# A change to a kernel

A Trainium2 kernel in raw Bass. Each change is traced through the code before it is run; then its result is given, and at the end why.

## The inputs

From the reference program:

~~~python
kernel_name = 'mk_macaron_d2_jaxref_r8_201f1c'
~~~

The reference program's inputs, by name, type and shape:

~~~text
L0_attn_hidden_states: float32 [4, 512, 256]
L0_attn_Wq: float32 [256, 1024]
L0_attn_Wk: float32 [256, 1024]
L0_attn_Wv: float32 [256, 256]
L0_attn_Wg: float32 [256, 256]
L0_attn_Wgk0: float32 [256, 16]
L0_attn_Wgk1: float32 [16, 1024]
L0_attn_bgk1: float32 [1024]
L0_attn_g_norm_w: float32 [32]
L0_attn_Wo: float32 [256, 256]
L0_ffn_gate_weight: float32 [64, 256]
L0_ffn_Wg: float32 [64, 176, 256]
L0_ffn_Wu: float32 [64, 176, 256]
L0_ffn_Wd: float32 [64, 256, 176]
L0_ffn_Sg: float32 [352, 256]
L0_ffn_Su: float32 [352, 256]
L0_ffn_Sd: float32 [256, 352]
L1_attn_W_q: float32 [256, 2048]
L1_attn_W_kv_down: float32 [256, 64]
L1_attn_W_kv_up: float32 [64, 2048]
L1_attn_W_o: float32 [2048, 256]
L1_ffn_Wr: float32 [256, 8]
L1_ffn_We: float32 [8, 256, 256]
L1_ffn_be: float32 [8, 256]
~~~

## The kernel

This version passes the check below. Parts that the changes do not touch are left out, as marked.

~~~python
from contextlib import ExitStack
import concourse.bass as bass
from concourse import mybir
ALU = mybir.AluOpType
ACT = mybir.ActivationFunctionType
AX = mybir.AxisListType.X
F32 = mybir.dt.float32
BF16 = mybir.dt.bfloat16
U32 = mybir.dt.uint32
F32R = mybir.dt.float32r
P = 128
B, T, D = 4, 512, 256
N = B * T
NT = N // P
TB = T // P
DC = D // P
EPS = 1e-5
E0, M0, TOPK, NG, TG, CAP = 64, 176, 6, 8, 3, 96
MH = 96
MHC = (0, M0 - MH)
AHEAD = 8
# ... lines 22 to 30 left out
class Steps:
    passed = None
    def __init__(self, eng, sem, step, per):
        self.eng, self.sem, self.before, self.per, self.n = eng, sem, step * per, per, 0
# ... lines 35 to 37 left out
    def settle(self, back=0):
        self.eng.wait_ge(self.sem, self.before + self.n - back)
    def settle_apart(self):
        self.settle()
        self.eng.sem_inc(self.passed, 1)
    def close(self):
        assert self.n == self.per, (self.n, self.per)
class Kit:
    def __init__(self, nc, ctx):
        self.nc, self.ctx, self.sems = nc, ctx, {}
    def sb(self, name, shape, dt=F32):
        return self.ctx.enter_context(self.nc.sbuf_tensor("sb_" + name, shape, dt))
# ... lines 50 to 53 left out
def scoped(nc, ctx):
    def sb(name, shape, dt=F32):
        return ctx.enter_context(nc.sbuf_tensor("sb_" + name, shape, dt))
# ... lines 57 to 65 left out
def row_stats(dve, k):
    done = k.sem("row_stats_steps")
    first = 2 * NT * k.norms
    for n in range(NT):
        dve.bn_stats(k.row_raw[:, n, :], k.X[:, n, :]).then_inc(done, 1)
    for n in range(NT):
        dve.wait_ge(done, first + n + 1)
# ... lines 73 to 80 left out
def layernorm(dve, k, n, out, ready):
    dve.tensor_scalar(out, k.X[:, n, :], k.row_mv[:, n, 0:1], k.row_rstd[:, bass.ds(n, 1)],
                      ALU.subtract, ALU.mult).then_inc(ready, 1)
# ... lines 84 to 156 left out
def dense_experts(nc, k, r, store=None, combine=None):
    stats_done, rstd_ready = k.sem("d_stats_steps"), k.sem("d_rstd_ready")
    xn_ready, xT_raw, xT_ready = k.sem("d_xn_ready"), k.sem("d_xT_psum_ready"), k.sem("d_xT_ready")
# ... lines 160 to 167 left out
    with ExitStack() as ctx:
        sb, ps = scoped(nc, ctx)
        we = [sb(f"d{r}_we_{part}", [P, DC, E1, D], F32R) for part in ("high", "low")]
# ... lines 171 to 175 left out
        xT = [sb(f"d{r}_xT{u}", [P, DC, P]) for u in range(2)]
        xTs = [[sb(f"d{r}_xT_{part}{u}", [P, DC, P], F32R) for part in ("high", "low")] for u in range(2)]
# ... lines 178 to 190 left out
        if combine is not None:
# ... lines 192 to 199 left out
        def live(n):
            return not isinstance(n, int) or n < NT
        def tiles(eng, body):
            with eng.Fori(0, NT // 2 - 2) as i:
                for u in range(2):
                    body(i * 2 + u, u)
            for n in range(NT - 4, NT):
                body(n, n % 2)
        @block.tensor
        def _(pe):
            pe.wait_ge(k.sem("w1_loaded"), 16 * 3)
            def transposed(n, u):
# ... lines 212 to 217 left out
                ins.then_inc(xT_raw, 1)
            def logits(n, u):
                g = n + r * NT
                pe.wait_ge(xT_ready, g + 2)
                for c in range(DC):
                    ins = pe.matmul(ps_r[:, :], xT[u][:, c, :], k.wr1[:, c, :], start=(c == 0), stop=(c == DC - 1))
                ins.then_inc(logits_ready, 1)
            def pair(n, u, j):
# ... lines 226 to 228 left out
                for xpart, wpart in ((0, 0), (0, 1), (1, 0)):
                    for c in range(DC):
                        ins = pe.matmul(ps_e[j][:, :, :], xTs[u][xpart][:, c, :], we[wpart][:, c, 2 * j:2 * j + 2, :],
# ... lines 232 to 256 left out
        def _(act):
            def copies(n, u):
                g = n + r * NT
                act.wait_ge(xT_raw, g + 1)
                act.activation(xT[u][:, :, :], ps_x[:, :, :], ACT.Copy).then_inc(xT_ready, 1)
                act.activation(xTs[u][0][:, :, :], ps_x[:, :, :], ACT.Copy).then_inc(high_ready, 1)
# ... lines 263 to 274 left out
            def tile(n, u):
# ... lines 276 to 279 left out
                act.activation(gateT[:, :], ps_g[:, :], ACT.Copy).then_inc(gateT_ready, 1)
# ... lines 281 to 286 left out
            for c in range(DC):
                act.activation(we[0][:, c, :, :], k.we1[:, c, :, :], ACT.Copy).then_inc(we_high, 1)
# ... lines 289 to 294 left out
        if combine is not None:
# ... lines 296 to 301 left out
        def _(dve):
# ... lines 303 to 311 left out
            def statistics(n, u):
                g = n + r * NT
                x = k.X[:, n, :]
                if combine is not None:
# ... lines 316 to 322 left out
            def add(n, u, *which):
                if combine is not None and live(n):
                    for j in which:
                        add_row(dve, k, combine, n, u, rows, j)
            def normalise(n, u):
                g = n + r * NT
                dve.wait_ge(rstd_ready, g + 1)
                dve.tensor_scalar(xn[u][:, :], k.X[:, n, :], mv[u][:, 0:1], rstd[u][:, 0:1],
                                  ALU.subtract, ALU.mult).then_inc(xn_ready, 1)
            def leaders(n, u):
# ... lines 333 to 335 left out
                dve.tensor_tensor(xTs[u][1][:, :, :], xT[u][:, :, :], xTs[u][0][:, :, :].bitcast(F32),
                                  ALU.subtract).then_inc(low_ready, 1)
# ... lines 338 to 342 left out
                dve.tensor_tensor(gap[:, :], top[:, 1:2], top[:, 0:1], ALU.subtract).then_inc(gap_ready, 1)
# ... lines 344 to 385 left out
            def tile(n, u):
# ... lines 387 to 413 left out
                else:
                    for part in rest:
                        part()
# ... lines 417 to 426 left out
            for c in range(DC):
                dve.wait_ge(we_high, r * DC + c + 1)
                dve.tensor_tensor(we[1][:, c, :, :], k.we1[:, c, :, :], we[0][:, c, :, :].bitcast(F32),
                                  ALU.subtract).then_inc(we_low, 1)
# ... lines 431 to 435 left out
        if store is not None:
# ... lines 437 to 442 left out
def route(nc, k, r):
    raw_loaded, fold_ready, fold_free = k.sem("w_fold_loaded"), k.sem("w_fold_ready"), k.sem("w_fold_free")
    xn_ready, xT_raw, xT_ready = k.sem("r_xn_ready"), k.sem("r_xT_psum_ready"), k.sem("r_xT_ready")
# ... lines 446 to 452 left out
    gu_ready, gu_copied, silu_ready = k.sem("s_gate_up_ready"), k.sem("s_gate_up_copied"), k.sem("s_silu_ready")
# ... lines 454 to 458 left out
    with ExitStack() as ctx:
        sb, ps = scoped(nc, ctx)
        xn = [sb(f"r{r}_xn{u}", [P, D]) for u in range(4)]
        xT = [sb(f"r{r}_xT{u}", [P, DC, P]) for u in range(2)]
# ... lines 463 to 482 left out
        last = sb(f"r{r}_last", [P, E0])
# ... lines 484 to 486 left out
        high = sb(f"r{r}_high", [CAP, E0])
# ... lines 488 to 514 left out
        def live(m, lag):
            return not isinstance(m, int) or 0 <= m - lag < NT
        def steps(eng, body):
            for m in range(PEEL * G):
                body(m, m % G, m // G - 1)
            with eng.Fori(PEEL, GN) as i:
                for t in range(G):
                    body(i * G + t, t, i - 1)
            for m in range(NT, LAST + 1):
                body(m, m % G, m // G - 1)
# ... lines 525 to 527 left out
        def _(sp):
# ... lines 529 to 533 left out
            def load_experts(first, last):
                for e in range(first, last):
                    sp.dma_start(k.wgu[e][:, :, :], k.w["wgu0"][e]).then_inc(k.sem(f"e_weights_got{e}"), 16)
# ... lines 537 to 554 left out
        def _(pe):
# ... lines 556 to 563 left out
            def shared(t, q):
                qq = q + r * GN
                if group(q) and t < len(MSC):
# ... lines 567 to 575 left out
                    ins.then_inc(gu_ready, 1)
# ... lines 577 to 585 left out
            def step(m, t, q):
                gm = m + r * NT
                qq = q + r * GN
                if live(m, 1):
# ... lines 590 to 595 left out
                    ins.then_inc(xT_raw, 1)
                    pe.wait_ge(xT_ready, g + 1)
                    for c in range(DC):
                        ins = pe.matmul(ps_r[u][:, :], xT[u][:, c, :], k.gateT[:, c, :], start=(c == 0), stop=(c == DC - 1))
# ... lines 600 to 612 left out
                if isinstance(m, int) and m - 3 == NT:
                    pe.wait_ge(slots_ready, (r + 1) * NT)
                    pe.wait_ge(xnT_ready, (r + 1) * NT)
                    pe.transpose(ps_x[0:E0, 0, :], last[:, :], k.ident[:, :]).then_inc(last_steps, 1)
# ... lines 617 to 635 left out
            steps(pe, step)
        @block.scalar
        def _(act):
            row_std(act, k)
            def step(m, t, q):
                gm = m + r * NT
                qq = q + r * GN
                if live(m, 1):
                    g, u = gm - 1, (t - 1) % 2
                    act.wait_ge(xT_raw, g + 1)
                    act.activation(xT[u][:, :, :], ps_x[:, :, :], ACT.Copy).then_inc(xT_ready, 1)
                    act.activation(xnT[:, :, bass.ds((m - 1) * P, P)], ps_x[:, :, :], ACT.Copy).then_inc(xnT_ready, 1)
# ... lines 648 to 652 left out
                if group(q) and t < len(MSC):
                    rows = MSC[t][1]
                    act.wait_ge(gu_ready, qq * 3 + (t + 1))
                    if t == 0:
                        act.wait_ge(down_ready, qq + 1)
                    act.activation(sgate[0:rows, t, :], ps_s[0][0:rows, :], ACT.Copy)
                    act.activation(sup[0:rows, t, :], ps_s[1][0:rows, :], ACT.Copy).then_inc(gu_copied, 1)
# ... lines 660 to 663 left out
                if folds(m):
                    act.wait_ge(fold_ready, fold_at[m] + 1)
                    if m in absorb_at:
                        c, h0 = absorb_at[m]
                        act.activation(k.absorb[:, c, h0 * LAT:(h0 + 8) * LAT], ps_f[:, :], ACT.Copy,
                                       scale=DH ** -0.5).then_inc(fold_free, 1)
                    else:
                        act.activation(k.mix[:, mix_at[m]:mix_at[m] + 2, :], ps_f[:, :].rearrange("p (a d) -> p a d", d=D),
                                       ACT.Copy).then_inc(fold_free, 1)
            steps(act, step)
        @block.gpsimd
        def _(pool):
            def step(m, t, q):
                gm = m + r * NT
                qq = q + r * GN
                if live(m, 4):
# ... lines 680 to 682 left out
                    for part in range(2):
                        pool.tensor_tensor(hot_tok[u][:, :, part, :], hot[u][:, :, :],
                                           spread(k.token_part[:, part, bass.ds(m - 4, 1)], 1, E0)
# ... lines 686 to 690 left out
            steps(pool, step)
        @block.vector
        def _(dve):
            dve.wait_ge(k.sem("x_loaded"), 16)
            row_stats(dve, k)
            dve.memset(last[:, :], 0.0).then_inc(begin_ready, 1)
            dve.memset(k.member_sum[:, 1, :], 0.0).then_inc(begin_ready, 1)
            dve.wait_ge(begin_ready, k.zeroed)
            def step(m, t, q):
                gm = m + r * NT
                qq = q + r * GN
                def normalised():
                    if live(m, 0):
                        dve.wait_ge(xn_stored[t], (gm + (4 - t)) * 4)
                        if not isinstance(m, int) or m > 3 or r > 0:
                            dve.wait_ge(xT_raw, gm - 3)
# ... lines 707 to 753 left out
                        slots()
                    hidden()
                    shared_added()
                    return
                u = (t - 1) % 2
                g = gm - 3
                s = Steps(dve, k.sem("r_steps"), g, 15)
                before = live(m, 4)
                dve.wait_ge(exp_ready, g + 1)
                s.mark(dve.reciprocal(rsum[:, :], esum[:, :]))
                if before:
                    positions()
                s.settle()
                s.mark(dve.tensor_scalar(score[:, :], ex[:, :], rsum[:, 0:1], None, ALU.mult))
                if before:
                    positions_k()
                s.settle()
                s.mark(dve.tensor_reduce(gmax[:, :], score[:, :].rearrange("p (g e) -> p g e", g=NG), AX, ALU.max))
                if before:
                    slots_capped()
                s.settle_apart()
                s.mark(dve.max(gtop[:, :], gmax[:, :]))
                if before:
                    slots()
                s.settle_apart()
                s.mark(dve.max_index(gtop_i[:, :], gtop[:, :], gmax[:, :]))
                normalised()
                s.settle()
                s.mark(dve.tensor_copy(gtop_f[:, :], gtop_i[:, 0:TG]))
                s.settle()
                s.mark(dve.tensor_tensor(ghot[:, :, :], repeat(k.iota64[:, 0:NG], TG, NG),
                                         spread(gtop_f[:, :], TG, NG), ALU.is_equal))
                s.settle()
                s.mark(dve.tensor_reduce(gmask[:, :], ghot[:, :, :].rearrange("p k g -> p g k"), AX, ALU.add))
                s.settle()
                s.mark(dve.tensor_tensor(masked[:, :].rearrange("p (g e) -> p g e", g=NG),
                                         score[:, :].rearrange("p (g e) -> p g e", g=NG),
                                         spread(gmask[:, :], NG, E0 // NG), ALU.mult))
                s.settle_apart()
                s.mark(dve.max(top[:, :], masked[:, :]))
                row_max()
                s.settle_apart()
                s.mark(dve.max_index(top_i[:, :], top[:, :], masked[:, :]))
                dve.tensor_scalar(k.weight[:, m - 3, :], top[:, 0:TOPK], 0.5, None, ALU.mult)
                if before:
                    dve.wait_ge(slots_ready, g)
                dve.wait_ge(onehot_free, g + 1)
                s.settle()
                s.mark(dve.tensor_copy(top_f[:, :], top_i[:, 0:TOPK]))
                s.settle()
                s.mark(dve.tensor_tensor(hot[u][:, :, :], repeat(k.iota64[:, :], TOPK, E0),
                                         spread(top_f[:, :], TOPK, E0), ALU.is_equal))
                s.settle()
                with nc.allow_low_precision(reason="sums of zeros and ones up to 16 are exact"):
                    dve.tensor_reduce(member[u][:, :], hot[u][:, :, :].rearrange("p k e -> p e k"), AX,
                                      ALU.add).then_inc(member_ready, 1)
                    dve.wait_ge(member_ready, g + 1)
                    s.mark(dve.tensor_tensor(k.member_sum[:, u, :], k.member_sum[:, 1 - u, :], member[u][:, :], ALU.add))
                s.mark(dve.scalar_tensor_tensor(out=last[:, :], in0=member[u][:, :], scalar=k.token1[:, bass.ds(m - 3, 1)],
                                                in1=last[:, :], op0=ALU.mult, op1=ALU.max))
                hidden()
                shared_added()
                s.settle()
                s.close()
            row_rstd(dve, k)
            for m in range(PEEL * G):
                step(m, m % G, m // G - 1)
            with dve.Fori(PEEL, GN) as i:
                for t in range(G):
                    step(i * G + t, t, i - 1)
            for m in range(NT, LAST + 1):
                step(m, m % G, m // G - 1)
                if m - 3 == NT:
                    dve.wait_ge(last_steps, 5 * r + 1)
                    dve.tensor_reduce(last_col[:, :], ps_x[0:E0, 0, :], AX, ALU.max).then_inc(last_steps, 1)
                    dve.wait_ge(last_steps, 5 * r + 2)
                    dve.tensor_scalar(k.last_slot[:, CAP - 1:CAP], last_col[:, :], -1.0, 0.0, ALU.add,
                                      ALU.max).then_inc(last_steps, 1)
                    dve.wait_ge(last_steps, 5 * r + 4)
                    dve.tensor_copy(high[:, :], kept_table[:, E0:2 * E0]).then_inc(last_steps, 1)
                    dve.wait_ge(last_steps, 5 * r + 5)
                    dve.tensor_tensor(k.table[:, :], high[:, :], kept_table[:, 0:E0], ALU.add)
    k.norms += 1
def pipelined(eng, body, first, last, unroll):
    rounds = (last + 1 - first) // unroll
    for s in range(first):
        body(s, s % unroll)
    assert first % unroll == 0
    with eng.Fori(0, rounds) as i:
        for u in range(unroll):
            body(i * unroll + (first + u), u)
    for s in range(first + rounds * unroll, last + 1):
# ... lines 846 to 851 stand in the diff
    w_got = [k.sem(f"e_weights_got{u}") for u in range(U)]
    xT_raw, xT_ready = k.sem("e_xT_psum_ready"), k.sem("e_xT_ready")
    gu_ready, act_ready, h_ready = k.sem("e_gate_up_ready"), k.sem("e_silu_ready"), k.sem("e_hidden_ready")
    hT_raw, hT_ready = k.sem("e_hT_psum_ready"), k.sem("e_hT_ready")
    dn_ready, y_ready = k.sem("e_down_ready"), k.sem("e_y_ready")
    y_stored = [k.sem(f"e_y_stored{u}") for u in range(2)]
    with ExitStack() as ctx:
        sb, ps = scoped(nc, ctx)
# ... lines 860 to 866 stand in the diff
        hT = [sb(f"e{r}_hT{u}", [MH, 2, CAP]) for u in range(2)]
        y = [sb(f"e{r}_y{u}", [CAP, D]) for u in range(2)]
        ps_x = [ps(f"e{r}_ps_x{u}", [P, DC, CAP]) for u in range(2)]
        ps_gu = [ps(f"e{r}_ps_gu{u}", [CAP, 2 * M0]) for u in range(2)]
        ps_h = [ps(f"e{r}_ps_h{u}", [MH, 2, CAP]) for u in range(2)]
        ps_y = [ps(f"e{r}_ps_y{u}", [CAP, D]) for u in range(2)]
        block = ctx.enter_context(nc.Block())
        last = E0 - 1 + LAG
        def later(s, n):
            return not isinstance(s, int) or s >= n or r > 0
        def live(s, lag):
            return not isinstance(s, int) or 0 <= s - lag < E0
        @block.sync
        def _(sp):
            def load(e, u):
                g = e + r * E0
                sp.wait_ge(gu_ready, g - (U - 1))
                sp.dma_start(wgu[u][:, :, :], k.w["wgu0"][e]).then_inc(w_got[u], 16)
                sp.wait_ge(dn_ready, g - (U - 1))
                sp.dma_start(wdn[u][:, :, :], k.w["wdn0"][e]).then_inc(w_got[u], 16)
            with sp.Fori(1, E0 // U) as i:
                for u in range(U):
                    load(i * U + u, u)
        @block.gpsimd
        def _(pool):
            for u in range(4):
                pool.wait_ge(k.sem(f"r_xn_stored{u}"), 16 * ((r + 1) * NT // 4 + 1))
            def gather(e, u):
                g = e + r * E0
                if later(e, GA):
                    pool.wait_ge(xT_raw, g - (GA - 1))
                pool_copy(pool, k, index[u][:, :], k.table[:, bass.ds(e, 1)]).then_inc(staged, 1)
                pool.wait_ge(staged, g + 1)
                pool.sem_inc(k.sem("passed"), 1)
                pool.indirect_dma_start(x[u][:, :], None, k.xn_rows[:, :],
                                        bass.IndirectOffsetOnAxis(ap=index[u][:, 0:1], axis=0)).then_inc(got[u], 16)
            pipelined(pool, gather, GA, E0 - 1, GA)
        @block.tensor
        def _(pe):
            def step(s, u):
                g = s + r * E0
                if live(s, 0):
                    v = u % 2
                    a = u % GA
                    pe.wait_ge(got[a], (g + (GA - a)) * (16 // GA))
                    if later(s, 2):
                        pe.wait_ge(xT_ready, g - 1)
                    for c in range(DC):
                        ins = pe.transpose(ps_x[v][:, c, :], x[a][:, c * P:(c + 1) * P], k.ident[0:CAP, 0:CAP])
                    ins.then_inc(xT_raw, 1)
                if live(s, 1):
                    v = (u - 1) % 2
                    pe.wait_ge(xT_ready, g)
                    pe.wait_ge(w_got[(u - 1) % U], (g - 1 + (U - (u - 1) % U)) * (32 // U))
                    if later(s, 3):
                        pe.wait_ge(h_ready, g - 2)
# ... lines 923 to 929 stand in the diff
                    v = u % 2
                    pe.wait_ge(h_ready, g - 1)
                    if later(s, 4):
                        pe.wait_ge(hT_ready, g - 3)
                    for c in range(2):
                        ins = pe.transpose(ps_h[v][:, c, :], h[v][:, MHC[c]:MHC[c] + MH], k.ident[0:CAP, 0:CAP])
                    ins.then_inc(hT_raw, 1)
                if live(s, 3):
                    v = (u - 1) % 2
                    pe.wait_ge(hT_ready, g - 2)
                    if later(s, 5):
                        pe.wait_ge(y_ready, g - 4)
                    for c in range(2):
                        ins = pe.matmul(ps_y[v][:, :], hT[v][:, c, :], wdn[(u - 3) % U][:, c, :],
                                        start=(c == 0), stop=(c == 1))
                    ins.then_inc(dn_ready, 1)
# ... lines 946 to 960 stand in the diff
                    act.wait_ge(gu_ready, g)
                    if later(s, 3):
                        act.wait_ge(h_ready, g - 2)
                    act.activation(sg[v][:, :], ps_gu[v][:, 0:M0], ACT.Silu).then_inc(act_ready, 1)
                if live(s, 3):
                    v = (u - 1) % 2
                    act.wait_ge(dn_ready, g - 2)
                    if later(s, 5):
                        act.wait_ge(y_stored[v], (g - (3 + v)) * 8)
                    act.activation(y[v][:, :], ps_y[v][:, :], ACT.Copy).then_inc(y_ready, 1)
# ... lines 971 to 988 stand in the diff
                if live(s, 1):
                    v = (u - 1) % 2
                    dve.wait_ge(act_ready, g)
                    if later(s, 3):
                        dve.wait_ge(hT_raw, g - 2)
                    dve.tensor_tensor(h[v][:, :], sg[v][:, :], ps_gu[v][:, M0:2 * M0], ALU.mult).then_inc(h_ready, 1)
                if live(s, 2):
                    v = u % 2
                    dve.wait_ge(hT_raw, g - 1)
# ... lines 998 to 1003 stand in the diff
    g = n + r * NT
    pool.wait_ge(k.sem("c_rows_used"), g + 1)
    pool_copy(pool, k, at[u][:, :], k.slot[:, n, :]).then_inc(staged, 1)
    pool.wait_ge(staged, g + 1)
    pool.sem_inc(k.sem("passed"), 1)
    for j in range(TOPK):
        pool.indirect_dma_start(rows[u][j][:, :], None, k.slot_rows[:, :],
                                bass.IndirectOffsetOnAxis(ap=at[u][:, j:j + 1], axis=0))\
            .then_inc(k.sem(f"c_rows_got{u}"), 16)
def add_row(dve, k, r, n, u, rows, j):
    g = n + r * NT
    x = k.X[:, n, :]
    added = k.sem("c_rows_added")
    if j == 0:
        dve.wait_ge(k.sem(f"c_rows_got{u}"), (g + (2 - u)) * (8 * TOPK))
    else:
        dve.wait_ge(added, g * TOPK + j)
    dve.scalar_tensor_tensor(out=x, in0=rows[u][j][:, :], scalar=k.weight[:, n, j:j + 1],
                             in1=x, op0=ALU.mult, op1=ALU.add).then_inc(added, 1)
def rows_all_added(dve, k, r, n):
    dve.wait_ge(k.sem("c_rows_added"), (n + r * NT) * TOPK + TOPK)
    dve.sem_inc(k.sem("c_rows_used"), 1)
def linear_attention(nc, k):
    stats_done, lnv_ready, rstd_ready = k.sem("g_stats_steps"), k.sem("g_ln_var_ready"), k.sem("g_rstd_ready")
    A = 3
    HG = H0 // 2
    MID = SUB // 2 - 1
    VW = H0 * DV
    xn_ready, abs_ready, soft_ready = k.sem("g_xn_ready"), k.sem("g_abs_ready"), k.sem("g_softplus_ready")
    cen_ready, edge_ready = k.sem("g_centred_ready"), k.sem("g_edges_ready")
    up_ready, down_ready = k.sem("g_exp_up_ready"), k.sem("g_exp_down_ready")
    sig_ready, v_ready, gw_ready = k.sem("g_sigmoid_ready"), k.sem("g_values_ready"), k.sem("g_gate_ready")
    act_steps, ln_steps, dve_steps, gate_steps, pool_steps = (k.sem("g_exp_steps"), k.sem("g_ln_steps"),
                                                              k.sem("g_state_steps"), k.sem("g_gate_steps"),
                                                              k.sem("g_gw_steps"))
    at_ready, at_masked = k.sem("g_scores_ready"), k.sem("g_scores_masked")
    sm_ready, kv_ready, kv_used = k.sem("g_state_ready"), k.sem("g_kv_ready"), k.sem("g_kv_used")
    o_ready, o_copied, sq_ready, on_ready = (k.sem("g_o_ready"), k.sem("g_o_copied"), k.sem("g_squares_ready"),
                                             k.sem("g_normed_ready"))
    out_ready, out_used = k.sem("g_out_ready"), k.sem("g_out_used")
    ms_ready, rms_ready = k.sem("g_mean_square_ready"), k.sem("g_rms_ready")
    edges_taken = k.sem("g_edges_taken")
    a_ready = [k.sem(f"g_bank_ready{a}") for a in range(A)]
    a_free = [k.sem(f"g_bank_free{a}") for a in range(A)]
    tr, low_unit, vg_units = [("tr", j) for j in range(TB)], [("low", 0)], [("vg", j) for j in range(TB)]
    z, qu, ku = ([(name, h) for h in range(H0)] for name in ("z", "q", "k"))
    kt = [[("kt", j, half) for half in range(2)] for j in range(TB)]
    oo = [("o", j) for j in range(TB)]
    stage_first = tr + low_unit + z + vg_units + qu + ku
    stage_round = (kt[0] + tr + low_unit + z[0:HG] + kt[1] + z[HG:] + oo[0:1] + vg_units[0:2] + kt[2] + vg_units[2:]
                   + oo[1:2] + kt[3] + oo[2:3] + qu[0:3] + oo[3:4] + qu[3:] + ku)
    stage_last = kt[0] + kt[1] + oo[0:1] + kt[2] + oo[1:2] + kt[3] + oo[2:4]
    for stage in (stage_first, stage_round, stage_last):
        assert len(stage) % A == 0
    def stage_at(order, base):
        return {key: m for m, key in enumerate(order)}, base
    first_uses, round_uses = len(stage_first) // A, len(stage_round) // A
    FIRST = stage_at(stage_first, 0)
    FINAL = stage_at(stage_last, first_uses + (B - 1) * round_uses)
    with ExitStack() as ctx:
        sb, ps = scoped(nc, ctx)
        xn = [sb(f"g_xn{j}", [P, D]) for j in range(TB)]
        xT = sb("g_xT", [P, DC, T])
        low = sb("g_low", [P, T])
        zm = sb("g_zm", [P, H0, T])
        za = sb("g_za", [P, H0, T])
        qp = sb("g_qp", [P, H0, T])
        kp = sb("g_kp", [P, H0, T])
        mid = sb("g_mid", [P, H0, NSUB])
        e_mid, e_all, e_mid_next, e_all_next, e_rest = (sb(f"g_e_{n}", [P, H0, NSUB])
                                                        for n in ("mid", "all", "mid_next", "all_next", "rest"))
        vg = sb("g_vg", [P, TB, 2 * VW])
        sig = sb("g_sig", [P, TB, VW])
        v = sb("g_v", [P, TB, VW])
        gw = sb("g_gw", [P, TB, VW])
        rows = [[sb(f"c0_rows{u}_{j}", [P, D]) for j in range(TOPK)] for u in range(2)]
        at = [sb(f"c0_at{u}", [P, TOPK], U32) for u in range(2)]
        raw = sb("g_raw", [P, TB, 6])
        mv = sb("g_mv", [P, TB, 2])
        ln_var = sb("g_ln_var", [P, TB])
        rstd = sb("g_rstd", [P, TB])
# ... lines 1085 to 1106 left out
        def emptied(eng, stage, key):
            m = stage[0][key]
            eng.wait_ge(a_free[m % A], stage[1] + (m // A + 2))
        def use(eng, stage, key):
            m = stage[0][key]
            eng.wait_ge(a_ready[m % A], stage[1] + (m // A + 1))
# ... lines 1113 to 1115 left out
        def rounds(eng, body):
            with eng.Fori(0, B - 2) as b:
                body(b, stage_at(stage_round, b * round_uses + first_uses))
            body(B - 2, stage_at(stage_round, (B - 2) * round_uses + first_uses))
# ... lines 1120 to 1122 left out
        def _(pe):
# ... lines 1124 to 1137 left out
            def low_rank(stage):
                for j in range(TB):
                    emptied(pe, stage, ("tr", j))
                to = take(stage, ("low", 0))
                for c in range(DC):
                    ins = pe.matmul(to[:, :], k.wgk0[:, c, :], xT[:, c, :], start=(c == 0), stop=(c == DC - 1))
                given(ins, stage, ("low", 0))
            def gates(stage, heads):
                emptied(pe, stage, ("low", 0))
                for h in heads:
                    to = take(stage, ("z", h))
                    given(pe.matmul(to[:, :], k.wgk1[:, h * DK:(h + 1) * DK], low[:, :], start=True, stop=True),
# ... lines 1150 to 1153 left out
            def values_gates(stage, tiles):
                for j in tiles:
                    to = take(stage, ("vg", j))
                    for c in range(DC):
                        ins = pe.matmul(to[:, :], xT[:, c, j * P:(j + 1) * P], k.wvg[:, c, :],
                                        start=(c == 0), stop=(c == DC - 1))
                    given(ins, stage, ("vg", j))
            def projected(stage, name, weights, heads):
                for h in heads:
                    to = take(stage, (name, h))
                    for c in range(DC):
                        ins = pe.matmul(to[:, :], weights[:, c, h * DK:(h + 1) * DK], xT[:, c, :],
# ... lines 1166 to 1237 left out
            rounds(pe, one_round)
# ... lines 1239 to 1241 left out
        def _(act):
# ... lines 1243 to 1251 left out
            def xT_copies(stage):
                for j in range(TB):
                    src = use(act, stage, ("tr", j))
                    act.activation(xT[:, :, j * P:(j + 1) * P], src[:, 0:D].rearrange("p (c t) -> p c t", c=DC),
                                   ACT.Copy).then_inc(freed(stage, ("tr", j)), 1)
            def low_copy(stage):
                src = use(act, stage, ("low", 0))
                act.activation(low[:, :], src[:, :], ACT.Copy).then_inc(freed(stage, ("low", 0)), 1)
# ... lines 1260 to 1264 left out
            def exps(b, half):
                part = za[:, half * HG:(half + 1) * HG, :]
                act.wait_ge(abs_ready, b * 2 + (half + 1))
                act.activation(part, part, ACT.Exp, scale=-1.0).then_inc(act_steps, 1)
            def lns(b, half):
                part = za[:, half * HG:(half + 1) * HG, :]
                act.wait_ge(act_steps, b * 2 + (half + 1))
                act.activation(part, part, ACT.Ln, bias=1.0).then_inc(soft_ready, 1)
            def vg_copies(stage, tiles):
                for j in tiles:
                    src = use(act, stage, ("vg", j))
                    act.activation(sig[:, j, :], src[:, VW:2 * VW], ACT.Exp, scale=-1.0)
                    act.activation(vg[:, j, :], src[:, :], ACT.Copy).then_inc(freed(stage, ("vg", j)), 1)
# ... lines 1278 to 1293 left out
            def kT_copies(stage, j):
                for half in range(2):
                    src = use(act, stage, ("kt", j, half))
                    act.activation(kT[:, half * HG:(half + 1) * HG, :],
                                   src[:, :].rearrange("p (h d) -> p h d", h=HG), ACT.Copy)\
                       .then_inc(freed(stage, ("kt", j, half)), 1)
            def o_copy(b, j):
                act.wait_ge(o_ready, b * TB + (j + 1))
                act.activation(o[j % 2][:, :, :], ps_o[:, :, :], ACT.Copy).then_inc(o_copied, 1)
            def oT_copy(stage, j):
                src = use(act, stage, ("o", j))
                act.activation(oT[:, :, :], src[:, 0:D].rearrange("p (c t) -> p c t", c=2),
                               ACT.Copy).then_inc(freed(stage, ("o", j)), 1)
# ... lines 1307 to 1356 left out
            rounds(act, one_round)
# ... lines 1358 to 1360 left out
        def _(pool):
# ... lines 1362 to 1398 left out
            rounds(pool, one_round)
            squares(B - 1, lambda j: None)
        @block.vector
        def _(dve):
# ... lines 1403 to 1417 left out
            def prepared(b, m):
                if exists(b):
                    j, part = m // 4, m % 4
                    if part < 3:
                        for row in (2 * part, 2 * part + 1):
# ... lines 1423 to 1426 left out
            def normalise(b):
                dve.wait_ge(rstd_ready, b + 1)
                for j in range(TB):
                    dve.tensor_scalar(xn[j][:, :], k.X[:, b * TB + j, :], mv[:, j, 0:1], rstd[:, j:j + 1],
                                      ALU.subtract, ALU.mult).then_inc(xn_ready, 1)
# ... lines 1432 to 1438 left out
            def log_gates(b, half):
# ... lines 1440 to 1442 left out
                s.mark(dve.scalar_tensor_tensor(out=zm[:, hs, :], in0=zm[:, hs, :], scalar=0.0, in1=za[:, hs, :],
                                                op0=ALU.min, op1=ALU.subtract))
# ... lines 1445 to 1452 left out
                for h in range(half * HG, (half + 1) * HG):
                    ins = dve.tensor_tensor(za[:, h, :].rearrange("p (c s) -> p c s", s=SUB),
                                            zm[:, h, :].rearrange("p (c s) -> p c s", s=SUB),
                                            over(mid[:, h, :], SUB), ALU.subtract)
                ins.then_inc(cen_ready, 1)
            def scale(b, stage, name, first, last):
                assert 4 * TB == 2 * H0
                dst, dec, by = (qp, zm, DK ** -0.5) if name == "q" else (kp, za, 1.0)
                for h in range(first, last):
# ... lines 1462 to 1536 left out
            rounds(dve, one_round)
# ... lines 1538 to 1540 left out
def latent_attention(nc, k):
# ... lines 1542 to 1562 left out
    with ExitStack() as ctx:
        sb, ps = scoped(nc, ctx)
        xn = [sb(f"m_xn{u}", [P, D]) for u in range(2)]
        xT = sb("m_xT", [P, DC, T])
        latT = [sb(f"m_latT_{part}", [P, T], F32R) for part in ("high", "low")]
# ... lines 1568 to 1581 left out
        def live(m, lag):
            return not isinstance(m, int) or 0 <= m - lag < NU
# ... lines 1584 to 1586 left out
        def steps(eng, body):
            for m in range(U2):
                body(m, m, 0)
            with eng.Fori(1, NU // U2) as i:
                for u in range(U2):
                    body(i * U2 + u, u, i)
            for m in range(NU, LAST + 1):
                body(m, m - NU, NU // U2)
# ... lines 1595 to 1600 left out
        def _(pe):
            pe.wait_ge(k.sem("w1_loaded"), 16 * 3)
            with pe.Fori(0, B) as b:
# ... lines 1604 to 1615 left out
                for c in range(DC):
                    ins = pe.matmul(to[:, :], k.wkv1[:, c, :], xT[:, c, :], start=(c == 0), stop=(c == DC - 1))
                ins.then_inc(bank_ready[LATT % 2], 1)
                to = take(LATK)
                for j in range(TB):
                    for c in range(DC):
                        ins = pe.matmul(to[:, j * LAT:(j + 1) * LAT], xT[:, c, j * P:(j + 1) * P], k.wkv1[:, c, 0:LAT],
                                        start=(c == 0), stop=(c == DC - 1))
                ins.then_inc(bank_ready[LATK % 2], 1)
                for p in range(PAIRS):
                    to = take(Q + p)
                    for c in range(DC):
                        ins = pe.matmul(to[:, :], k.absorb[:, c, p * P:(p + 1) * P], xT[:, c, :],
                                        start=(c == 0), stop=(c == DC - 1))
                    ins.then_inc(bank_ready[(Q + p) % 2], 1)
                def step(m, u, i):
# ... lines 1632 to 1647 left out
                    for part in range(UP):
                        pair = pair_at(m, u, i, VLAG + part)
                        if pair is None:
                            continue
                        par = place(u, VLAG + part)[0]
                        half, t = part // TB, part % TB
                        queries = slice(half * (T // 2), (half + 1) * (T // 2))
                        if part == 0:
# ... lines 1656 to 1660 left out
                        if part == UP - 1:
                            ins.then_inc(v_ready, 1)
                steps(pe, step)
# ... lines 1664 to 1672 left out
        def _(act):
            row_std(act, k)
            with act.Fori(0, B) as b:
# ... lines 1676 to 1678 left out
                for j in range(TB):
                    act.activation(xT[:, :, j * P:(j + 1) * P], use(TR + j)[:, 0:D].rearrange("p (c t) -> p c t", c=DC),
                                   ACT.Copy).then_inc(bank_free[j % 2], 1)
                act.activation(latT[0][:, :], use(LATT), ACT.Copy).then_inc(high_ready, 1)
                act.activation(lat[:, :, :], use(LATK)[:, 0:TB * LAT].rearrange("p (t l) -> p t l", l=LAT),
                               ACT.Copy).then_inc(bank_free[LATK % 2], 1)
                for p in range(PAIRS):
                    src = use(Q + p)
                    act.activation(qa[0:LAT, 2 * p, :], src[0:LAT, :], ACT.Copy)
                    act.activation(qa[LAT:P, 2 * p + 1, :], src[LAT:P, :], ACT.Copy).then_inc(high_ready, 1)
                def step(m, u, i):
                    g = b * NU + m
                    if live(m, TLAG):
                        par, tile, hh = place(u, TLAG)
                        act.wait_ge(pT_raw, g - (TLAG - 1))
                        act.activation(pT[par][:, hh, :, tile * P:(tile + 1) * P], ps_p[(u - TLAG) % 2][:, :, :],
                                       ACT.Copy).then_inc(pT_ready, 1)
# ... lines 1696 to 1700 left out
                    if pair is not None:
                        act.wait_ge(v_ready, b * PAIRS + pair + 1)
                        act.activation(oT[:, pair, :], ps_v[place(u, OLAG)[0]][:, :], ACT.Copy).then_inc(o_copied, 1)
                steps(act, step)
# ... lines 1705 to 1727 left out
        def _(dve):
            row_stats(dve, k)
            row_rstd(dve, k)
            with dve.Fori(0, B) as b:
# ... lines 1732 to 1736 left out
                dve.tensor_tensor(latT[1][:, :], bank[LATT % 2], latT[0][:, :].bitcast(F32),
                                  ALU.subtract).then_inc(bank_free[LATT % 2], 1)
                for p in range(PAIRS):
                    src = bank[(Q + p) % 2]
                    dve.wait_ge(high_ready, b * (PAIRS + 1) + (p + 2))
                    dve.tensor_tensor(qa[LAT:P, 2 * p, :], src[0:LAT, :], qa[0:LAT, 2 * p, :].bitcast(F32), ALU.subtract)
                    dve.tensor_tensor(qa[0:LAT, 2 * p + 1, :], src[LAT:P, :], qa[LAT:P, 2 * p + 1, :].bitcast(F32),
                                      ALU.subtract).then_inc(bank_free[(Q + p) % 2], 1)
                def step(m, u, i):
# ... lines 1746 to 1757 left out
                steps(dve, step)
# ... lines 1759 to 1763 left out
def expert_layer(nc, k, r):
    with ExitStack() as ctx:
        k.wgu = [ctx.enter_context(nc.sbuf_tensor(f"e{r}_wgu{u}", [P, DC, 2 * M0], F32)) for u in range(AHEAD)]
# ... lines 1767 to 1839 left out
def arrange(a):
# ... lines 1841 to 1845 left out
    down_chunks[:, 2 * MH - M0:, 1] = down[:, MH:M0]
    gu = np.concatenate([a["L0_ffn_Wg"].transpose(0, 2, 1), a["L0_ffn_Wu"].transpose(0, 2, 1)], axis=2)
    return {
# ... lines 1849 to 1860 left out
        "wgu0": c(gu.reshape(E0, DC, P, 2 * M0).transpose(0, 2, 1, 3)),
# ... lines 1862 to 1876 left out
~~~

## The check

Each version is built for the chip and then run in the instruction-level simulator with its race detector on. The run must end, and the outputs must be finite and agree with the reference within bounds. A version can fail by a data race, a semaphore race, a deadlock, NaN or inf, wrong values, a read of memory that it has not written, or a refusal by the build. The simulator fills memory that was never written with NaN and refuses most reads of bytes that still belong to an earlier tile. The race detector takes semaphore waits and drains, with what follows from them, as order. Queue order serves between TensorE's matmuls and transposes, except in the row-tile case below; on another engine it does not order a compute instruction's write after an earlier compute instruction's read, whatever the distance. It also counts as data races, when nothing orders them, two engines on one PSUM bank and 32-partition quadrant, reads included; two matmuls from different row tiles of one tiling mode into one bank and quadrant; and two Pool instructions in which different Q7 cores both read or both write the same 16 partitions, the cores being counted from each operand's start partition. A wait on an engine's compute instruction covers its earlier compute instructions. Most reads of SBUF or PSUM bytes last written under another tensor's name are refused, padding included.

## Change 1, to the kernel above

~~~diff
--- before.py
+++ after.py
@@ -846,6 +846,7 @@
         body(s, s % unroll)
 def routed_experts(nc, k, r):
     x_high, w_high, w_low = k.sem("e_xT_high_ready"), k.sem("e_weights_high_ready"), k.sem("e_weights_low_ready")
+    WA = 4
     U, GA, LAG = AHEAD, 4, 3
     staged = k.sem("e_index_staged")
     got = [k.sem(f"e_tokens_got{u}") for u in range(GA)]
@@ -860,7 +861,7 @@
         index = [sb(f"e{r}_index{u}", [CAP, 1], U32) for u in range(GA)]
         x = [sb(f"e{r}_x{u}", [CAP, D]) for u in range(GA)]
         xT = [[sb(f"e{r}_xT_{part}{u}", [P, DC, CAP], F32R) for part in ("high", "low")] for u in range(2)]
-        ws = [[sb(f"e{r}_wgu_{part}{u}", [P, DC, 2 * M0], F32R) for part in ("high", "low")] for u in range(2)]
+        ws = [[sb(f"e{r}_wgu_{part}{u}", [P, DC, 2 * M0], F32R) for part in ("high", "low")] for u in range(WA)]
         wgu, wdn = k.wgu, k.wdn
         sg = [sb(f"e{r}_sg{u}", [CAP, M0]) for u in range(2)]
         h = [sb(f"e{r}_h{u}", [CAP, M0]) for u in range(2)]
@@ -923,7 +924,7 @@
                     pe.wait_ge(w_low, g)
                     products = [(xpart, wpart, c) for xpart, wpart in ((0, 0), (0, 1), (1, 0)) for c in range(DC)]
                     for n, (xpart, wpart, c) in enumerate(products):
-                        ins = pe.matmul(ps_gu[v][:, :], xT[v][xpart][:, c, :], ws[v][wpart][:, c, :],
+                        ins = pe.matmul(ps_gu[v][:, :], xT[v][xpart][:, c, :], ws[(u - 1) % WA][wpart][:, c, :],
                                         start=(n == 0), stop=(n == len(products) - 1))
                     ins.then_inc(gu_ready, 1)
                 if live(s, 2):
@@ -946,15 +947,19 @@
             pipelined(pe, step, U, last, U)
         @block.scalar
         def _(act):
+            def split(e, u):
+                g = e + r * E0
+                act.wait_ge(w_got[u % U], (g + (U - u % U)) * (32 // U))
+                if later(e, WA):
+                    act.wait_ge(gu_ready, g - (WA - 1))
+                act.activation(ws[u % WA][0][:, :, :], wgu[u % U][:, :, :], ACT.Copy).then_inc(w_high, 1)
             def step(s, u):
                 g = s + r * E0
                 if live(s, 0):
                     v = u % 2
-                    act.wait_ge(w_got[u % U], (g + (U - u % U)) * (32 // U))
+                    act.wait_ge(xT_raw, g + 1)
                     if later(s, 2):
                         act.wait_ge(gu_ready, g - 1)
-                    act.activation(ws[v][0][:, :, :], wgu[u % U][:, :, :], ACT.Copy).then_inc(w_high, 1)
-                    act.wait_ge(xT_raw, g + 1)
                     act.activation(xT[v][0][:, :, :], ps_x[v][:, :, :], ACT.Copy).then_inc(x_high, 1)
                 if live(s, 1):
                     v = (u - 1) % 2
@@ -971,18 +976,22 @@
                     act.wait_ge(y_ready, g - 2)
                     act.dma_start(k.slot_rows.rearrange("(e c) d -> e c d", c=CAP)[s - 3], y[v][:, :])\
                        .then_inc(y_stored[v], 16)
+                if live(s, -1):
+                    split(s + 1, u + 1)
+            split(0, 0)
             pipelined(act, step, U, last, U)
             for v in range(2):
                 act.wait_ge(y_stored[v], 16 * ((r + 1) * E0 // 2))
         @block.vector
         def _(dve):
+            def split(e, u):
+                dve.wait_ge(w_high, e + (r * E0 + 1))
+                dve.tensor_tensor(ws[u % WA][1][:, :, :], wgu[u % U][:, :, :], ws[u % WA][0][:, :, :].bitcast(F32),
+                                  ALU.subtract).then_inc(w_low, 1)
             def step(s, u):
                 g = s + r * E0
                 if live(s, 0):
                     v = u % 2
-                    dve.wait_ge(w_high, g + 1)
-                    dve.tensor_tensor(ws[v][1][:, :, :], wgu[u % U][:, :, :], ws[v][0][:, :, :].bitcast(F32),
-                                      ALU.subtract).then_inc(w_low, 1)
                     dve.wait_ge(x_high, g + 1)
                     dve.tensor_tensor(xT[v][1][:, :, :], ps_x[v][:, :, :], xT[v][0][:, :, :].bitcast(F32),
                                       ALU.subtract).then_inc(xT_ready, 1)
@@ -998,6 +1007,9 @@
                     if later(s, 4):
                         dve.wait_ge(dn_ready, g - 3)
                     dve.tensor_copy(hT[v][:, :, :], ps_h[v][:, :, :]).then_inc(hT_ready, 1)
+                if live(s, -1):
+                    split(s + 1, u + 1)
+            split(0, 0)
             pipelined(dve, step, U, last, U)
 def gather_tile(pool, k, r, n, u, rows, at):
     staged = k.sem("c_slots_staged")
~~~

### Trace

1. Hunks in order.
   - Hunk 1 adds `WA = 4`.
   - Hunk 2 makes `ws` four pairs instead of two, names `e{r}_wgu_high0..3` and `low0..3`, each [128, 2, 352] F32R.
   - Hunk 3 moves the PE read from `ws[v]` to `ws[(u - 1) % WA]`.
   - Hunk 4 adds `split(e, u)` on ACT: it waits on `w_got` and `gu_ready`, writes `ws[u % WA][0]` and increments `w_high`. The weight copy leaves `step`, and the `xT_raw` wait moves up.
   - Hunk 5 ends each ACT step with `if live(s, -1): split(s + 1, u + 1)` and calls `split(0, 0)` before `pipelined`. On DVE it adds the matching `split` and removes the subtraction of weights from `step`.
   - Hunk 6 ends the DVE step the same way.

2. Space. Each added tensor takes 2 * 352 * 4 = 2816 bytes per partition, and four are added, which makes 11264 bytes. The other tensors live at that point are partly in lines left out, so the total cannot be formed. This leaves a small residual risk of a refusal.

3. Do slot indices agree? Expert e is written at `u % WA` with u + 1 passed for s + 1.
   - In the loop s = 8i' + u with 8 divisible by 4, so (u + 1) % 4 = (s + 1) % 4.
   - PE at step s multiplies expert s - 1 in slot (u - 1) % 4. For u = 0 Python gives 3, and s - 1 = 7 mod 8 is slot 3.
   - `wgu[u % U]` with u + 1 = 8 gives 0, the right buffer for s + 1 = 16.
   - The indices agree. The operands keep their former kinds: ACT copies SBUF fp32 to F32R, and DVE subtracts SBUF from SBUF.

4. Is a `ws` slot rewritten while in use? Expert 4 reuses slot 0. ACT waits `gu_ready, g - (WA - 1)` = 1, so expert 0's products are complete. PE waited `w_low, g` before those products, so DVE's read of `ws[0][0]` and write of `ws[0][1]` for expert 0 are also complete. DVE's new write of the low part follows `w_high` 5, which follows that ACT wait. For e = 0..3 the slots are fresh and `later(e, WA)` is false at r = 0. At r = 1 the wait is for 64 + e - 3, which is met from e = 0 by the 64 counts of the first layer for e up to 3. No race here.

5. Is `wgu` overwritten too early? SP waits `gu_ready, g - (U - 1)` before reloading. For e = 8 that is 1, so expert 0's products are done, hence `w_low` 1, hence both splits of expert 0 have read `wgu[0]`. That is closed by `pe.wait_ge(w_low, g)` ahead of the products.

6. The `xT` part. ACT still waits `xT_raw, g + 1`, and `gu_ready, g - 1` from s = 2, before it writes `xT[v][0]`. DVE waits `x_high, g + 1` before it reads `ps_x[v]` and writes the low part. The removed blocks carried only the `w_got` and `w_high` waits, and both reappear in `split`. DVE reads `wgu` after `w_high`, which ACT raises after its `w_got` wait, so the data has landed.

7. Early trips for a cycle.
   - `split(0, 0)` on ACT waits `w_got[0]` >= (0 + 8) * 4 = 32, the two preloads of 16.
   - Step 0 waits `xT_raw` 1, then split(1, 1) waits `w_got[1]` >= (1 + 7) * 4 = 32.
   - Step 7 ends with split(8, 8): `w_got[0]` >= (8 + 8) * 4 = 64, the first SP reload, which needs `gu_ready` 1 and `dn_ready` 1. Expert 0's down product is PE step 3, whose inputs come from earlier ACT and DVE steps (`hT_ready` 1 from DVE step 2).
   - A middle trip, s = 31, does split(32, 8): 160, the fifth pair for buffer 0, needing `gu_ready` 25 and `dn_ready` 25. PE step 27 gives the latter.
   - No cycle appears so far.

8. The last trips. `last` = 64 - 1 + 3 = 66 and `pipelined(act, step, U, last, U)` has rounds = (66 + 1 - 8) // 8 = 59 // 8 = 7. The Fori therefore covers s = 8 up to 8 + 6 * 8 + 7 = 63, and the Python tail covers 64, 65 and 66. Is s = 63 an int there? No: it is `i * unroll + (first + u)`, a loop value.

9. What does `live(s, -1)` return in that loop? `live` is `not isinstance(s, int) or 0 <= s - lag < E0`. With a loop value the first term is True, so the bound 0 <= 64 < 64, which would be False, is never tested. The instructions of `split(s + 1, u + 1)` are emitted for u = 7 and run on every round, the seventh included. With lag 0 to 3 the loop's steps 8..63 were all truly live; lag -1 is the first one that is not.

10. At s = 63, r = 0: ACT runs split(64, 8). Its first line is `act.wait_ge(w_got[u % U], (g + (U - u % U)) * (32 // U))` with g = 64, so it is `w_got[0]` >= (64 + 8) * 4 = 288. What raises `w_got[0]`? The preload gives 32, fixed by expert 0's own wait of 32 and one `wgu[0]` buffer. `sp.Fori(1, E0 // U)` runs i = 1..7 and adds 7 * 32 = 224. The sum is 256, short of 288.

11. Could a later preload supply the rest? The next layer's `load_experts` belongs to a later block, with its own `k.wgu`. Even if that could run ahead, in the last layer nothing loads afterwards: the wait is for 32 more than all loads ever made. So in some layer the wait is certainly unmet, and ACT stands there.

12. What depends on ACT then? Its step 64 holds the Silu of expert 63, which DVE needs for `h_ready`, PE for `hT_raw` and the last `dn_ready`, and the final stores. DVE likewise stops in split(64, 8) at `w_high` >= 65, which only the blocked ACT copy could raise. Nothing finishes.

13. Remaining places. The unpaired split would also write `ws[0]` for an expert 64, but it never starts. The builder sees legal code here: `e` appears only in wait values and no address goes out of range.

14. Weighing. The reuse of `ws` slots and `wgu` closes on `gu_ready` and `w_low`. The certain fault on every schedule is the extra split at s = 63 in the Fori, whose `w_got[0]` wait for 288 meets a count of 256. A space refusal would come earlier but only as a possibility. The forecast is a hang in the expert block.

Verdict before the run: it deadlocks (chance of passing: 4 in 100).

### Result

The version deadlocked.

~~~text
DeadlockException: Deadlock detected!
simulate(): machine quiescent with 6 timeline(s) still parked — deadlock:
  Core 0: SP waits for PL, PL waits for ACT, ACT waits for SP.
  The program has branches, so an instruction said to be still to come may never run.
  Core 0: SP is stuck at I-3106 (EventSemaphore): barrier_Pool_Activation_PE_DVE_SP_release (Sem97) is 0 and must be >= 1. PL I-3109 (EventSemaphore) would add 4, but comes 1 instruction after I-3108, where PL is stuck; 6 more instructions would add to it.
  Core 0: PL is stuck at I-3108 (EventSemaphore): barrier_Pool_Activation_PE_DVE_SP_gather (Sem96) is 1 and must be >= 4. ACT I-3099 (Drain, just before kernel.py:1256) would add 1, but comes 17 instructions after I-2875, where ACT is stuck; 26 more instructions would add to it.
  Core 0: ACT is stuck at I-2875 (EventSemaphore, just before kernel.py:955): e_weights_got0 (Sem135) is 256 and must be >= 288. SP I-6195 (DMACopy, kernel.py:536) would add 16, but comes 14 instructions after I-3106, where SP is stuck; 3 more instructions would add to it.
  Core 0: PE is stuck at I-2584 (EventSemaphore, just before kernel.py:936): e_hidden_ready (Sem160) is 63 and must be >= 64. DVE I-2987 (TensorTensor, kernel.py:1003) adds 1 on each pass of its loop, and DVE is stuck in that loop at I-3082; 24 more instructions would add to it.
  ... the rest is left out
~~~

## Trying a fix

Steps 9 and 10 found this fault: ACT's line shows `e_weights_got0` at 256 against 288, the wait of `split(64, 8)` at s = 63. DVE is stuck in its loop, so PE's line shows `e_hidden_ready` at 63 against 64. Both engines' splits need the bound.

~~~diff
--- before.py
+++ after.py
@@ -980,5 +980,7 @@
                     split(s + 1, u + 1)
             split(0, 0)
-            pipelined(act, step, U, last, U)
+            pipelined(act, step, U, E0 - 2, U)
+            for s in range(E0 - 1, last + 1):
+                step(s, s % U)
             for v in range(2):
                 act.wait_ge(y_stored[v], 16 * ((r + 1) * E0 // 2))
@@ -1011,5 +1013,7 @@
                     split(s + 1, u + 1)
             split(0, 0)
-            pipelined(dve, step, U, last, U)
+            pipelined(dve, step, U, E0 - 2, U)
+            for s in range(E0 - 1, last + 1):
+                step(s, s % U)
 def gather_tile(pool, k, r, n, u, rows, at):
     staged = k.sem("c_slots_staged")
~~~

With `E0 - 2` the loop has 55 // 8 = 6 rounds, steps 8 to 55. Steps 56 to 66 then run with plain integers, so `live(63, -1)` is false and the last split is expert 63's, on both engines. Every wait keeps its value, and the build already accepted the space. The risk left is a race that the deadlock hid in the second half of the expert layer or in the next layer; the reuse waits make that unlikely. Chance of passing: 92 in 100.

The patched version passed the check.

The run confirms that both layers finish with right values and no race; the patched version was not run on a chip. The patch cures the fault: the split of an expert 64 is no longer emitted. It keeps the four slots and the lead of one step. It gives up one loop round on ACT and DVE, whose eight steps become unrolled code. Neither edit was tested alone.

## Why change 1 failed

The guard decides it: `not isinstance(s, int) or 0 <= s - lag < E0` tests its bound only for a Python int. Before the change every lag was 0 to 3, so each loop step was truly live, and the `w_got` wait under lag 0 ran only for experts 0 to 63.

The rule is in the code. A chip would hang too: the wait cannot be met, and the Trainium skill's page on debugging hangs lists unsatisfiable semaphore waits as a cause. That is not run.

The trace in hindsight. Steps 8 to 10 decided it and hold. The message settles the doubt of step 11, which left open whether a later preload could help and in which layer the stop comes. That load, SP's DMACopy I-6195, lies beyond the barrier, so the run already stops in the first layer. Step 12's Silu chain matches PE's stop. Its DVE stop at `w_high` 65 is likely: the message shows DVE stuck in its loop at I-3082 but prints no semaphore for it. Step 2's space doubt, which rested on left-out lines, is closed, since the version was built and ran. The pass of the patched version bears out steps 4 to 6: no race was hidden behind the deadlock.

To carry over. When a change gives a software-pipelined body a new lag, and its liveness guard is true for every loop value, work out the loop's first and last steps and check that the new lag is live at both. Here a lead of one step needed the loop to end by step 62, and it ran to 63.
